# A change to a kernel

A Trainium2 kernel in Tile. Each change is traced through the code before it is run; then its result is given, and at the end why.

## The inputs

From the reference program:

~~~python
kernel_name = 'mk_gnn_resnorm_d4_gnn_r8_95ef42'
~~~

The reference program's inputs, by name, type and shape:

~~~text
x: float32 [12500, 128]
src: int32 [200000]
dst: int32 [200000]
edge_weight: float32 [200000]
L1_gnn_W_conv: float32 [128, 128]
L1_gnn_b_conv: float32 [128]
L1_gnn_gate_W: float32 [128, 64]
L1_gnn_gate_b: float32 [64]
L1_gnn_W1: float32 [64, 128, 256]
L1_gnn_b1: float32 [64, 256]
L1_gnn_W2: float32 [64, 256, 128]
L1_gnn_b2: float32 [64, 128]
L1_gnn_bn_gamma: float32 [128]
L1_gnn_bn_beta: float32 [128]
L3_gnn_W1: float32 [128, 128]
L3_gnn_b1: float32 [128]
L3_gnn_W2: float32 [128, 128]
L3_gnn_b2: float32 [128]
L3_gnn_Wres: float32 [128, 128]
L3_gnn_bres: float32 [128]
~~~

## The kernel

This version passes the check below. Parts that the changes do not touch are left out, as marked.

~~~python
from contextlib import ExitStack
import numpy as np
import concourse.bass as bass
import concourse.tile as tile
from concourse import mybir
from concourse._compat import with_exitstack
# ... lines 7 to 12 stand in the diff
AX = mybir.AxisListType
PSUM = bass.MemoryType.PSUM
DRAM = bass.MemoryType.DRAM
P = 128
N = 12500
D = 128
NT = 98
NP = NT * P
LAST = N - (NT - 1) * P
E = 200000
EC = 1564
EP = P * EC
NBLK = EP // P
NK = 13
NCH = NK * P
PAD = NP
W0 = D + 2
NE = 64
TOPK = 2
HID = 256
CAP = 2 * -(-N * TOPK // NE)
TT = 112
NTT = 7
SL = TT * NTT
DUMP = NE * SL
# ... lines 38 to 43 stand in the diff
    V, S, G, T, Y = nc.vector, nc.scalar, nc.gpsimd, nc.tensor, nc.sync
    const = ctx.enter_context(tc.tile_pool(name="const", bufs=1))
    dram = ctx.enter_context(tc.tile_pool(name="dram", bufs=1, space=DRAM))
    jp = const.tile([P, P], I32, name="jp")
    G.iota(jp, pattern=[[1, P]], base=0, channel_multiplier=-1)
    iota_i = const.tile([P, P], I32, name="iota_i")
    G.iota(iota_i, pattern=[[1, P]], base=0, channel_multiplier=0)
    iota = const.tile([P, P], F32, name="iota")
    V.tensor_copy(iota, iota_i)
    iota_b = const.tile([P, P], BF16, name="iota_b")
    V.tensor_copy(iota_b, iota_i)
    ident = const.tile([P, P], F32, name="ident")
    V.tensor_scalar(ident, jp, 0.0, None, op0=OP.is_equal)
    below = const.tile([P, P], F32, name="below")
    V.tensor_scalar(below, jp, 0.0, None, op0=OP.is_gt)
    below_b = const.tile([P, P], BF16, name="below_b")
    V.tensor_copy(below_b, below)
    ones = const.tile([P, P], F32, name="ones")
    V.memset(ones, 1.0)
    ones_b = const.tile([P, P], BF16, name="ones_b")
    V.memset(ones_b, 1.0)
    def column(name):
        t = const.tile([P, 1], F32, name="c_" + name)
        Y.dma_start(t, a[name].rearrange("(p o) -> p o", o=1))
        return t
    def row(name, n=D):
        t = const.tile([P, n], F32, name="r_" + name)
        Y.dma_start(t, a[name].partition_broadcast(P))
        return t
    def matrix(name, n=D):
        t = const.tile([P, n], F32, name="m_" + name)
        Y.dma_start(t, a[name])
        return t
# ... lines 77 to 82 stand in the diff
    odeg = const.tile([P, NT], F32, name="odeg")
    inv = const.tile([P, NT], F32, name="inv")
# ... lines 85 to 93 stand in the diff
        shape = list(v.shape)
        s = pool.tile(shape, F32, name=tag + "_s")
        r = pool.tile(shape, F32, name=tag + "_r")
        S.activation(s, v, AF.Sqrt)
        V.reciprocal(r, s)
        V.tensor_mul(r, r, v)
# ... lines 100 to 102 left out
    def newton_rsqrt(pool, v, tag):
        shape = list(v.shape)
        s = pool.tile(shape, F32, name=tag + "_s")
        r = pool.tile(shape, F32, name=tag + "_r")
        S.activation(s, v, AF.Sqrt)
# ... lines 108 to 110 left out
        V.tensor_scalar(s, s, -0.5, 1.5, op0=OP.mult, op1=OP.add)
        V.tensor_mul(r, r, s)
        return r
    def bc(v, n):
        return v[:, :, None].to_broadcast([P, v.shape[1], n])
    def layernorm(pool, z, o):
        g = z.shape[1]
        m = pool.tile([P, g], F32, name="ln_m")
        V.tensor_reduce(m, z, AX.X, OP.add)
        V.tensor_scalar_mul(m, m, -1.0 / D)
        zc = pool.tile([P, g, D], F32, name="ln_zc")
        V.tensor_tensor(zc, z, bc(m, D), OP.add)
        sq = pool.tile([P, g, D], F32, name="ln_sq")
        S.activation(sq, zc, AF.Square)
        v = pool.tile([P, g], F32, name="ln_v")
        V.tensor_reduce(v, sq, AX.X, OP.add)
        V.tensor_scalar(v, v, 1.0 / D, LN_EPS, op0=OP.mult, op1=OP.add)
        r = newton_rsqrt(pool, v, "ln")
        V.tensor_tensor(o, zc, bc(r, D), OP.mult)
    def node_rows(table, t0, t1):
        return table[t0 * P:t1 * P, :].rearrange("(t p) f -> p t f", p=P)
# ... lines 132 to 182 stand in the diff
        with tc.tile_pool(name=f"rank{i}", bufs=1) as rk, tc.tile_pool(name=f"rps{i}", bufs=1, space=PSUM) as rps:
            h = rk.tile([P, NB1], F32, name="h")
            V.tensor_sub(h[:, 0:NT], hv[:, 1:NT + 1], hv[:, 0:NT])
            V.tensor_scalar(h[:, NT:NB1], hv[:, NT:NB1], -1.0, float(EC), op0=OP.mult, op1=OP.add)
            b_ps = rps.tile([P, NB1], F32, name="b_ps")
            T.matmul(b_ps, below, h, start=True, stop=True)
            carry = rk.tile([P, NB1], F32, name="carry")
            V.tensor_tensor(carry, cum[:, 0:NB1], b_ps, OP.add)
            keep = rk.tile([P, NB1, KB], BF16, name="keep")
            V.memset(keep, 1.0)
            V.memset(keep[:, :, 0:1], 0.0)
            oh = rk.tile([P, NB1, KB], F32, name="oh")
            oh0 = rk.tile([P, NB1], F32, name="oh0")
            inc = rk.tile([P, NB1, KB], F32, name="inc")
            pos = rk.tile([P, KB], F32, name="pos")
            rows = packed[i].rearrange("r (j k) -> (r j) k", k=3)
            for c in range(0, EC, KB):
                V.tensor_tensor(oh, hi[:, None, c:c + KB].to_broadcast([P, NB1, KB]),
                                bc(iota[:, 0:NB1], KB), OP.is_equal)
                V.tensor_copy(oh0, oh[:, :, 0])
                V.tensor_add(oh[:, :, 0], oh[:, :, 0], carry)
                V.tensor_tensor_scan(inc.rearrange("p b k -> p (b k)"), keep.rearrange("p b k -> p (b k)"),
                                     oh.rearrange("p b k -> p (b k)"), 0.0, OP.mult, OP.add)
                V.tensor_copy(carry, inc[:, :, KB - 1])
                V.tensor_copy(oh[:, :, 0], oh0)
                V.tensor_mul(oh, oh, inc)
                V.tensor_reduce(pos, oh.rearrange("p b k -> p k b"), AX.X, OP.add)
                V.tensor_scalar_add(pos_i[:, c:c + KB], pos, -1.0)
                for k in range(c, c + KB):
                    st = G.indirect_dma_start(
                        out=rows, out_offset=bass.IndirectOffsetOnAxis(ap=pos_i[:, k:k + 1], axis=0),
                        in_=pack[:, k, :], in_offset=None)
# ... lines 215 to 229 stand in the diff
            V.tensor_scalar_min(row[:, k * P:(k + 1) * P], tp[:, 1 - key, :], float(NP - 1))
# ... lines 231 to 242 stand in the diff
        dst_i = pa.tile([P, EC], I32, name="dst_i")
        w_f = pa.tile([P, EC], F32, name="w_f", tag="spare")
        Y.dma_start(src_i, a["src"][0:EP].rearrange("(p c) -> p c", c=EC))
        S.dma_start(dst_i, a["dst"][0:EP].rearrange("(p c) -> p c", c=EC))
        Y.dma_start(w_f, a["edge_weight"].rearrange("(p c) -> p c", c=EC))
        V.memset(X[:, NT - 1, :], 0.0)
        for g in range(0, NT, GM):
            g1 = min(g + GM, NT - 1)
            Y.dma_start(X[:, g:g1, :], node_rows(a["x"], g, g1))
        Y.dma_start(X[:LAST, NT - 1, :], a["x"][(NT - 1) * P:N, :])
        pack = pa.tile([P, EC, 3], F32, name="pack")
        V.tensor_copy(pack[:, :, 0], src_i)
        V.tensor_copy(pack[:, :, 1], dst_i)
        S.copy(pack[:, :, 2], w_f)
        V.tensor_scalar(src_i, src_i, 7, None, op0=OP.logical_shift_right)
        s_hi = pa.tile([P, EC], BF16, name="s_hi")
        V.tensor_copy(s_hi, src_i)
        nxt_i = pa.tile([P, EC], I32, name="nxt_i", tag="spare")
        V.tensor_scalar(nxt_i, dst_i, P - 1, None, op0=OP.bitwise_and)
        V.tensor_copy(d_lo, nxt_i)
# ... lines 263 to 270 stand in the diff
                Y.dma_start(nxt_i, a["dst"][1:EP + 1].rearrange("(p c) -> p c", c=EC))
                V.tensor_scalar(nxt_i, nxt_i, 7, None, op0=OP.logical_shift_right)
                V.tensor_tensor(nxt_i, dst_i, nxt_i, OP.is_gt)
                V.tensor_reduce(hv[:, NT + 1:NT + 2], nxt_i, AX.X, OP.add)
# ... lines 275 to 285 stand in the diff
            S.activation(sq, X[:, g:g + GM, :], AF.Square)
            V.tensor_reduce(ss[:, g:g + GM], sq, AX.X, OP.add)
        sm = pa.tile([P, NT], F32, name="sm")
        V.tensor_scalar_max(sm, ss, EPS * EPS)
        un = newton_sqrt(pa, sm, "un")
        th = pa.tile([P, NT], F32, name="th")
        S.activation(th, un, AF.Tanh)
# ... lines 293 to 296 left out
        V.tensor_scalar(ss, ss, -1.0, 1.0, op0=OP.mult, op1=OP.add)
        V.tensor_scalar_max(ss, ss, EPS)
        V.reciprocal(ss, ss)
        V.tensor_scalar_mul(ss, ss, 2.0)
        V.tensor_mul(th, th, ss)
        V.tensor_scalar_add(ss, ss, -1.0)
        for g in range(0, NT, GM):
            tb = wk.tile([P, GM, D + 1], F32, name="tb")
# ... lines 305 to 359 stand in the diff
                    hi = hp.tile([P, 4, NT], BF16, name="hi")
                    V.tensor_tensor(hi, bc(d_hi[:, c0:c0 + 4], NT),
# ... lines 362 to 373 stand in the diff
        p = pool.tile([P, NT], F32, name="at_p")
        V.tensor_scalar_mul(p, u, 1.0 / 13.0)
        for k in (11, 9, 7, 5, 3):
            V.scalar_tensor_tensor(p, p, 1.0 / k, u, op0=OP.add, op1=OP.mult)
        V.scalar_tensor_tensor(p, p, 1.0, z, op0=OP.add, op1=OP.mult)
        q = pool.tile([P, NT], F32, name="at_q")
        V.tensor_scalar(q, z, -1.0, 1.0, op0=OP.mult, op1=OP.add)
        V.reciprocal(q, q)
        V.scalar_tensor_tensor(q, z, 1.0, q, op0=OP.add, op1=OP.mult)
        r = pool.tile([P, NT], F32, name=tag)
        S.activation(r, q, AF.Ln)
        V.tensor_scalar_mul(r, r, 0.5)
        V.tensor_sub(p, p, r)
        V.tensor_scalar(q, z, 0.25, None, op0=OP.is_lt)
# ... lines 388 to 392 left out
    with tc.tile_pool(name="f0", bufs=1) as pf, tc.tile_pool(name="f0w", bufs=2) as wk:
# ... lines 394 to 396 left out
        sg = pf.tile([P, NT], F32, name="sg")
        V.tensor_scalar(sg, den, 0.0, None, op0=OP.is_ge)
# ... lines 399 to 407 left out
            sq = wk.tile([P, GM, D], F32, name="sq0")
# ... lines 409 to 415 left out
        at = artanh(pf, z, "at1")
        sc = pf.tile([P, NT], F32, name="sc")
        S.activation(sc, at, AF.Tanh, scale=0.5)
# ... lines 419 to 425 left out
        at = artanh(pf, z, "at2")
        V.reciprocal(vn, vn)
        V.tensor_mul(at, at, vn)
        V.tensor_mul(sc, sc, at)
        dm = pf.tile([P, NT], F32, name="dm")
        V.tensor_scalar_max(dm, deg, 1.0)
        V.tensor_copy(inv, newton_rsqrt(pf, dm, "dm"))
        for g in range(0, NT, GM):
            zz = wk.tile([P, GM, D], F32, name="zz")
# ... lines 435 to 447 stand in the diff
    gate_b = row("L1_gnn_gate_b", NE)
    bn_g = row("L1_gnn_bn_gamma")
    bn_b = row("L1_gnn_bn_beta")
    m_w1 = matrix("L3_gnn_W1")
    m_w2 = matrix("L3_gnn_W2")
    m_wr = matrix("L3_gnn_Wres")
# ... lines 454 to 460 stand in the diff
        run = pm.tile([P, NE], F32, name="run")
        V.memset(run, 0.0)
        dump = pm.tile([P, NT, TOPK], F32, name="dump")
        dump_i = pm.tile([P, NT, TOPK], I32, name="dump_i")
        G.iota(dump_i.rearrange("p t k -> p (t k)"), pattern=[[P, NT * TOPK]], base=DUMP, channel_multiplier=1)
        V.tensor_copy(dump, dump_i)
        with tc.tile_pool(name="rt", bufs=2) as wk, tc.tile_pool(name="rtb", bufs=2, space=PSUM) as pb, \
                tc.tile_pool(name="rts", bufs=2, space=PSUM) as psm:
            iota_e = iota[:, None, 0:NE].to_broadcast([P, GM, NE])
            for t0 in range(0, NT, GM):
                acc = A3[:, t0:t0 + GM, 0:D]
                V.tensor_tensor(acc, acc, bc(inv[:, t0:t0 + GM], D), OP.mult)
                pt = pb.tile([P, 8, P], F32, name="pt")
                for i in range(GM):
                    T.transpose(pt[:, i, :], A3[:, t0 + i, 0:D], ident)
                aT = wk.tile([P, GM, P], F32, name="aT")
                S.copy(aT, pt[:, 0:GM, :])
                pn = pb.tile([P, 8, P], F32, name="pt")
                T.matmul(pn[:, 0:4, :], w_conv, aT[:, 0:4, :], start=True, stop=True)
                T.matmul(pn[:, 4:GM, :], w_conv, aT[:, 4:GM, :], start=True, stop=True)
# ... lines 481 to 493 left out
                hot = wk.tile([P, TOPK, GM, NE], F32, name="hot")
# ... lines 495 to 546 left out
        with tc.tile_pool(name="ex", bufs=3) as wk, tc.tile_pool(name="exb", bufs=2, space=PSUM) as pb, \
                tc.tile_pool(name="exh", bufs=2, space=PSUM) as ph_, tc.tile_pool(name="exc", bufs=1) as pc:
# ... lines 549 to 588 left out
        with tc.tile_pool(name="cm", bufs=12) as wk:
            for t in range(NT):
                for k in range(TOPK):
                    yk = wk.tile([P, D], F32, name="yk")
                    G.indirect_dma_start(out=yk, out_offset=None, in_=ybuf[:, :],
                                         in_offset=bass.IndirectOffsetOnAxis(ap=come[:, t, k:k + 1], axis=0))
                    o = A3[:, t, 0:D]
                    V.scalar_tensor_tensor(o, yk, gates[:, t, k:k + 1], o, op0=OP.mult, op1=OP.add)
    with tc.tile_pool(name="bn", bufs=1) as pf, tc.tile_pool(name="bnw", bufs=2) as wk, \
            tc.tile_pool(name="bnp", bufs=1, space=PSUM) as pp:
        def node_mean(get, name):
            ps = pp.tile([P, 4, D], F32, name=name + "_ps")
# ... lines 601 to 609 left out
        for g in range(0, NT, GM):
            zc = A3[:, g:g + GM, 0:D]
            V.tensor_tensor(zc, zc, mean[:, None, :].to_broadcast([P, GM, D]), OP.subtract)
        def squares(t, n, r):
            sq = wk.tile([P, 4, D], F32, name="bsq")
            S.activation(sq[:r, 0:n, :], A3[:r, t:t + n, 0:D], AF.Square)
# ... lines 616 to 620 left out
        inn = const.tile([P, NT], F32, name="inn")
        outn = const.tile([P, NT], F32, name="outn")
        for o, dg in ((inn, deg), (outn, odeg)):
            d1 = pf.tile([P, NT], F32, name="d1")
            V.tensor_scalar(d1, dg, 1.0, 1.0, op0=OP.add, op1=OP.max)
            V.tensor_copy(o, newton_rsqrt(pf, d1, "d1"))
        for g in range(0, NT, GM):
            zz = wk.tile([P, GM, D], F32, name="zz")
            V.tensor_tensor(zz, A3[:, g:g + GM, 0:D], mul[:, None, :].to_broadcast([P, GM, D]), OP.mult)
            V.tensor_tensor(zz, zz, bn_b[:, None, :].to_broadcast([P, GM, D]), OP.add)
            V.tensor_add(zz, zz, X[:, g:g + GM, :])
# ... lines 632 to 639 stand in the diff
            zz = wk.tile([P, GM, D], F32, name="zz")
            V.tensor_tensor(zz, xg, bc(inn[:, g:g + GM], D), OP.mult)
            V.tensor_tensor(zz, zz, A3[:, g:g + GM, 0:D], OP.add)
# ... lines 643 to 650 stand in the diff
        V.tensor_add(bias, r_b2, r_br)
        for t0 in range(0, NT, GM):
            xg = X[:, t0:t0 + GM, :]
            hg = A3[:, t0:t0 + GM, 0:D]
            V.tensor_tensor(hg, hg, xg, OP.add)
            both = []
            for name, get in (("h", lambda t: A3[:, t, 0:D]), ("x", lambda t: X[:, t, :])):
                pt = pp.tile([P, 8, P], F32, name="pt")
                for i in range(GM):
                    T.transpose(pt[:, i, :], get(t0 + i), ident)
                tT = wk.tile([P, GM, P], F32, name=name + "T")
                S.copy(tT, pt[:, 0:GM, :])
                both.append(tT)
            hT, xT = both
            pu = pp.tile([P, 8, P], F32, name="pt")
            T.matmul(pu[:, 0:4, :], m_w1, hT[:, 0:4, :], start=True, stop=True)
            T.matmul(pu[:, 4:GM, :], m_w1, hT[:, 4:GM, :], start=True, stop=True)
            uT = wk.tile([P, GM, P], F32, name="uT")
            S.activation(uT, pu[:, 0:GM, :], AF.Relu, bias=c_b1)
# ... lines 670 to 703 left out
~~~

## The check

Each version is built for the chip and then run in the instruction-level simulator with its race detector on. The run must end, and the outputs must be finite and agree with the reference within bounds. A version can fail by a data race, a semaphore race, a deadlock, NaN or inf, wrong values, a read of memory that it has not written, or a refusal by the build. The simulator fills memory that was never written with NaN and refuses most reads of bytes that still belong to an earlier tile. Tile gives a tile its slot at its first write; tiles of one tag take their slots in the order in which the code first writes them, while other ready work may be reordered; a deadlock over slots is found when the kernel is built.

## Change 1, to the kernel above

~~~diff
--- before.py
+++ after.py
@@ -7,6 +7,8 @@
 from concourse.bass import ds
 F32 = mybir.dt.float32
 BF16 = mybir.dt.bfloat16
+FP16 = mybir.dt.float16
+I16 = mybir.dt.int16
 I32 = mybir.dt.int32
 AF = mybir.ActivationFunctionType
 OP = mybir.AluOpType
@@ -38,6 +40,40 @@
 EPS = 1e-15
 LN_EPS = 1e-5
 GM = 7
+RB = 18
+NBLK0 = NT * RB + 2
+HT = 24
+HC = HT * P
+HB = 9
+NS = 7
+NKL = 7
+NL = NKL * P
+WC = 16
+NW = NL // WC
+WT = 4
+BANK = 512
+MAXC = 256
+def windows(nodes):
+    m = 200000.0 * nodes / N
+    out = []
+    for j in range(HB):
+        lo = hi = None
+        for q in range(int(4 * m) + 1):
+            x, y = q / 4.0, N * (q / 4.0 / m) ** 2
+            if x + 5.0 * x ** 0.5 <= P * j:
+                lo = y
+            if hi is None and x - 5.0 * x ** 0.5 >= P * (j + 1):
+                hi = y
+        lo = 0 if j == 0 else min(HC, int(lo // 64 * 64))
+        hi = HC if hi is None else min(HC, int(-(-hi // 64) * 64))
+        if lo == 0 and hi > BANK // 2:
+            hi = max(hi, BANK)
+        if hi - lo > 2048:
+            lo, hi = (lo + hi) // 2 // 64 * 64 - 1024, (lo + hi) // 2 // 64 * 64 + 1024
+        out.append((lo, hi))
+    return out
+WIN = windows(P)
+WIN_LAST = windows(LAST)
 @with_exitstack
 def gnn_kernel(ctx: ExitStack, tc: tile.TileContext, a, out: bass.AP):
     nc = tc.nc
@@ -77,6 +113,9 @@
     e_row = const.tile([P, NCH], I32, name="e_row")
     e_loc = const.tile([P, NCH], F32, name="e_loc")
     e_off = const.tile([1, NCH], I32, name="e_off")
+    l_slot = e_off[:, 0:NL]
+    l_base = e_off[:, NL:NL + NW]
+    fast_i = const.tile([P, 1], I32, name="fast_i")
     d_lo = const.tile([P, EC], BF16, name="d_lo")
     d_hi = const.tile([P, EC], BF16, name="d_hi")
     deg = const.tile([P, NT], F32, name="deg")
@@ -85,9 +124,12 @@
     xpool = ctx.enter_context(tc.tile_pool(name="x", bufs=1))
     X = xpool.tile([P, NT, D], F32, name="X")
     table0 = dram.tile([NP, D + 1], F32, name="table0")
-    tables = [dram.tile([NP, D], F32, name=f"table{i}") for i in (1, 2, 3)]
-    packed = [dram.tile([NBLK, 3 * P], F32, name=f"packed{i}") for i in (0, 1)]
+    tables = [dram.tile([NP, 3 * D], BF16, name=f"table{i}") for i in (1, 2, 3)]
+    packed = [dram.tile([n, 3 * P], F32, name=f"packed{i}") for i, n in ((0, NBLK0), (1, NBLK))]
     off_d = [dram.tile([NK, P], I32, name=f"off_d{i}") for i in (0, 1)]
+    slot_d = dram.tile([NKL, P], I32, name="slot_d")
+    base_d = dram.tile([NKL, P // WC], I32, name="base_d")
+    counts = dram.tile([NT, P, HC], BF16, name="counts")
     buf = dram.tile([DUMP + NT * TOPK * P, D], F32, name="buf")
     ybuf = dram.tile([DUMP, D], F32, name="ybuf")
     def newton_sqrt(pool, v, tag):
@@ -132,51 +174,78 @@
     def count_below(hi, hv, seen):
         for b in range(1, NT + 1):
             V.tensor_scalar(seen, hi, float(b), None, op0=OP.is_lt, op1=OP.add, accum_out=hv[:, b:b + 1])
-    def chunks(pool, pps, cum, i, off):
-        cum_i = pool.tile([P, NT + 2], I32, name=f"cum_i{i}")
-        V.tensor_copy(cum_i, cum)
-        first_i = pool.tile([P, NT], I32, name="first_i")
-        V.tensor_scalar(first_i, cum_i[:, 0:NT], 7, None, op0=OP.logical_shift_right)
-        last_i = pool.tile([P, NT], I32, name="last_i")
-        V.tensor_scalar_add(last_i, cum_i[:, 1:NT + 1], float(P - 1))
-        V.tensor_scalar(last_i, last_i, 7, None, op0=OP.logical_shift_right)
-        nb = pool.tile([P, NT], F32, name="nb")
-        V.tensor_tensor(nb, last_i, first_i, OP.subtract)
-        some = pool.tile([P, NT], F32, name="some")
-        V.tensor_tensor(some, cum[:, 1:NT + 1], cum[:, 0:NT], OP.is_gt)
+    def chunks(pool, pps, start, count, nblk, nk, keep=None):
+        s_i = pool.tile([P, NT], I32, name="ck_s")
+        V.tensor_copy(s_i, start)
+        first_i = pool.tile([P, NT], I32, name="ck_first")
+        V.tensor_scalar(first_i, s_i, 7, None, op0=OP.logical_shift_right)
+        last = pool.tile([P, NT], F32, name="ck_last")
+        V.tensor_tensor(last, start, count, OP.add)
+        V.tensor_scalar_add(last, last, float(P - 1))
+        V.tensor_copy(s_i, last)
+        V.tensor_scalar(s_i, s_i, 7, None, op0=OP.logical_shift_right)
+        nb = pool.tile([P, NT], F32, name="ck_nb")
+        V.tensor_tensor(nb, s_i, first_i, OP.subtract)
+        some = pool.tile([P, NT], F32, name="ck_some")
+        V.tensor_scalar(some, count, 0.0, None, op0=OP.is_gt)
         V.tensor_mul(nb, nb, some)
-        end = pool.tile([P, NT], F32, name="end")
+        if keep is not None:
+            V.tensor_mul(nb, nb, keep)
+        end = pool.tile([P, NT], F32, name="ck_end")
         V.tensor_tensor_scan(end, ones[:, 0:NT], nb, 0.0, OP.mult, OP.add)
-        shift = pool.tile([P, NT], F32, name="shift")
+        shift = pool.tile([P, NT], F32, name="ck_shift")
         V.tensor_sub(shift, nb, end)
         V.tensor_tensor(shift, shift, first_i, OP.add)
-        ci_i = pool.tile([P, NK], I32, name="ci_i")
+        ci_i = pool.tile([P, NK], I32, name="ck_ci_i")
         G.iota(ci_i, pattern=[[P, NK]], base=0, channel_multiplier=1)
-        ci = pool.tile([P, NK], F32, name="ci")
+        ci = pool.tile([P, NK], F32, name="ck_ci")
         V.tensor_copy(ci, ci_i)
-        cmpt = pool.tile([P, NK, NT], F32, name="cmpt")
-        V.tensor_tensor(cmpt, end[:, None, :].to_broadcast([P, NK, NT]), bc(ci, NT), OP.is_le)
-        tl = pool.tile([P, NK], F32, name=f"tl{i}")
-        V.tensor_reduce(tl, cmpt, AX.X, OP.add)
-        V.tensor_scalar_min(tl, tl, float(NT - 1))
-        V.tensor_tensor(cmpt, iota[:, None, 0:NT].to_broadcast([P, NK, NT]), bc(tl, NT), OP.is_equal)
-        V.tensor_tensor(cmpt, cmpt, shift[:, None, :].to_broadcast([P, NK, NT]), OP.mult)
-        blk = pool.tile([P, NK], F32, name="blk")
-        V.tensor_reduce(blk, cmpt, AX.X, OP.add)
-        V.tensor_add(blk, blk, ci)
-        V.tensor_scalar_min(blk, blk, float(NBLK - 1))
-        blk_i = pool.tile([P, NK], I32, name=f"blk_i{i}")
-        V.tensor_copy(blk_i, blk)
+        cmpt = pool.tile([P, NK, NT], F32, name="ck_cmpt")
+        V.tensor_tensor(cmpt[:, 0:nk], end[:, None, :].to_broadcast([P, nk, NT]), bc(ci[:, 0:nk], NT), OP.is_le)
+        tl = pool.tile([P, NK], F32, name="ck_tl")
+        V.tensor_reduce(tl[:, 0:nk], cmpt[:, 0:nk], AX.X, OP.add)
+        V.tensor_scalar_min(tl[:, 0:nk], tl[:, 0:nk], float(NT - 1))
+        V.tensor_tensor(cmpt[:, 0:nk], iota[:, None, 0:NT].to_broadcast([P, nk, NT]), bc(tl[:, 0:nk], NT),
+                        OP.is_equal)
+        V.tensor_tensor(cmpt[:, 0:nk], cmpt[:, 0:nk], shift[:, None, :].to_broadcast([P, nk, NT]), OP.mult)
+        blk = pool.tile([P, NK], F32, name="ck_blk")
+        V.tensor_reduce(blk[:, 0:nk], cmpt[:, 0:nk], AX.X, OP.add)
+        V.tensor_add(blk[:, 0:nk], blk[:, 0:nk], ci[:, 0:nk])
+        V.tensor_scalar_min(blk[:, 0:nk], blk[:, 0:nk], float(nblk - 1))
+        blk_i = pool.tile([P, NK], I32, name="ck_blk_i")
+        V.tensor_copy(blk_i[:, 0:nk], blk[:, 0:nk])
+        return tl, blk_i, end
+    def offsets(pool, pps, tl, width, i, off):
         to = pool.tile([P, NK], F32, name="to")
-        V.tensor_scalar_mul(to, tl, float(W0))
-        V.tensor_scalar_mul(tl, tl, float(P))
+        V.tensor_scalar_mul(to, tl, float(width))
         to_ps = pps.tile([NK, P], F32, name="to_ps")
         T.transpose(to_ps, to, ident)
         to_i = pool.tile([NK, P], I32, name="to_i")
         V.tensor_copy(to_i, to_ps)
         Y.dma_start(off_d[i], to_i)
         Y.dma_start(off, off_d[i].rearrange("k p -> (k p)").rearrange("(o c) -> o c", o=1))
-        return cum_i, tl, blk_i
+    def window_slots(pool, pps, tl, bad):
+        t_ps = pps.tile([NKL, P], F32, name="t_ps")
+        T.transpose(t_ps, tl[:, 0:NKL], ident)
+        t = pool.tile([NKL, P // WC, WC], F32, name="ws_t")
+        V.tensor_copy(t.rearrange("k w c -> k (w c)"), t_ps)
+        base = pool.tile([NKL, P // WC], F32, name="ws_base")
+        V.tensor_reduce(base, t, AX.X, OP.min)
+        V.tensor_scalar_min(base, base, float(NT - WT))
+        V.tensor_tensor(t, t, base[:, :, None].to_broadcast([NKL, P // WC, WC]), OP.subtract)
+        over = pool.tile([NKL, P], F32, name="ws_over")
+        V.tensor_scalar(over, t.rearrange("k w c -> k (w c)"), float(WT - 1), None, op0=OP.is_gt)
+        V.tensor_reduce(bad[0:NKL], over, AX.X, OP.add)
+        V.tensor_scalar(t, t, float(WT - 1), float(P), op0=OP.min, op1=OP.mult)
+        V.tensor_scalar_mul(base, base, float(P))
+        t_i = pool.tile([NKL, P], I32, name="ws_t_i")
+        V.tensor_copy(t_i, t.rearrange("k w c -> k (w c)"))
+        b_i = pool.tile([NKL, P // WC], I32, name="ws_b_i")
+        V.tensor_copy(b_i, base)
+        Y.dma_start(slot_d, t_i)
+        Y.dma_start(l_slot, slot_d.rearrange("k p -> (k p)").rearrange("(o c) -> o c", o=1))
+        Y.dma_start(base_d, b_i)
+        Y.dma_start(l_base, base_d.rearrange("k p -> (k p)").rearrange("(o c) -> o c", o=1))
     def rank_and_store(hi, hv, cum, pack, pos_i, i):
         KB = 17
         NB1 = NT + 1
@@ -215,15 +284,17 @@
                     if k:
                         tc.declare_no_dep(st.ins, group=f"rank{i}", reason="each edge has a row of its own")
                     tc.add_to_no_dep_group(f"rank{i}", st.ins)
-    def take_chunks(wk, pps, tl, blk_i, i, row, loc, wgt):
+    def take_chunks(pool, wk, pps, tl, blk_i, i, nk, row, loc, wgt):
         key = i
-        for k in range(NK):
+        n0 = pool.tile([P, NK], F32, name="tc_n0")
+        V.tensor_scalar_mul(n0[:, 0:nk], tl[:, 0:nk], float(P))
+        for k in range(nk):
             gt = wk.tile([P, 3 * P], F32, name="gt")
             G.indirect_dma_start(out=gt, out_offset=None, in_=packed[i][:, :],
                                  in_offset=bass.IndirectOffsetOnAxis(ap=blk_i[:, k:k + 1], axis=0))
             g3 = wk.tile([P, 3, P], F32, name="g3")
             V.tensor_copy(g3, gt.rearrange("p (j k) -> p k j", k=3))
-            V.tensor_scalar(g3[:, key, :], g3[:, key, :], tl[:, k:k + 1], None, op0=OP.subtract)
+            V.tensor_scalar(g3[:, key, :], g3[:, key, :], n0[:, k:k + 1], None, op0=OP.subtract)
             tp = pps.tile([P, 3, P], F32, name="tp", bufs=2)
             for j in range(3 if wgt is not None else 2):
                 T.transpose(tp[:, j, :], g3[:, j, :], ident)
@@ -231,12 +302,84 @@
             S.copy(loc[:, k * P:(k + 1) * P], tp[:, key, :])
             if wgt is not None:
                 S.copy(wgt[:, k * P:(k + 1) * P], tp[:, 2, :])
+    def count_edges(bad, cum):
+        with tc.tile_pool(name="ce", bufs=1) as pc, tc.tile_pool(name="cew", bufs=2) as wk, \
+                tc.tile_pool(name="ced", bufs=8) as dp, \
+                tc.tile_pool(name="cet", bufs=1, space=PSUM) as tp_, \
+                tc.tile_pool(name="ceb", bufs=5, space=PSUM) as bp:
+            hs = pc.tile([P, NT, HB], F32, name="hs")
+            hd = pc.tile([P, NT, HB], F32, name="hd")
+            for k in range(NT // NS):
+                gt = wk.tile([NS * RB, 3 * P], F32, name="ce_gt")
+                Y.dma_start(gt, packed[0][k * NS * RB:(k + 1) * NS * RB, :])
+                g2 = wk.tile([NS * RB, 2, P], F32, name="ce_g2")
+                V.tensor_copy(g2, gt.rearrange("p (j k) -> p k j", k=3)[:, 0:2, :])
+                tp = tp_.tile([P, 2, P], F32, name="ce_tp")
+                for j in range(2):
+                    T.transpose(tp[:, j, 0:NS * RB], g2[:, j, :], ident[:NS * RB, :NS * RB])
+                for j, o in ((0, hs), (1, hd)):
+                    S.copy(o[:, k * NS:(k + 1) * NS, :],
+                           tp[:, j, 0:NS * RB].rearrange("p (s b) -> p s b", b=RB)[:, :, 0:HB])
+            first_i = pc.tile([P, NT, HB], I32, name="ce_first_i")
+            G.iota(first_i, pattern=[[P, NT], [0, HB]], base=0, channel_multiplier=0)
+            first = pc.tile([P, NT, HB], F32, name="ce_first")
+            V.tensor_copy(first, first_i)
+            V.tensor_sub(hs, hs, first)
+            for j in range(HB):
+                for t, (lo, hi) in ((slice(0, NT - 1), WIN[j]), (slice(NT - 1, NT), WIN_LAST[j])):
+                    d, m = hd[:, t, j:j + 1], first[:, t, j:j + 1]
+                    V.tensor_scalar(m, d, float(lo), None, op0=OP.is_ge)
+                    V.scalar_tensor_tensor(m, d, float(hi), m, op0=OP.is_lt, op1=OP.mult)
+                    V.tensor_scalar_add(d, d, float(-lo))
+            found = pc.tile([P, 1], F32, name="found")
+            V.tensor_reduce(found, first.rearrange("p t b -> p (t b)"), AX.X, OP.add)
+            f_ps = tp_.tile([P, 1], F32, name="f_ps")
+            T.matmul(f_ps, ones, found, start=True, stop=True)
+            V.tensor_tensor(bad[:, 0:1], f_ps, cum[:, HT:HT + 1], OP.not_equal)
+            iota_h = pc.tile([P, 2048], FP16, name="iota_h")
+            ih_i = pc.tile([P, 2048], I16, name="ih_i")
+            G.iota(ih_i, pattern=[[1, 2048]], base=0, channel_multiplier=0)
+            V.tensor_copy(iota_h, ih_i)
+            out_ps = tp_.tile([P, NT], F32, name="out_ps")
+            for s in range(NT):
+                win = WIN_LAST if s == NT - 1 else WIN
+                used = [j for j in range(HB) if win[j][1] > win[j][0]]
+                at = wk.tile([P, HC], BF16, name="ce_at")
+                sel, to = {}, {}
+                for j in used:
+                    w = win[j][1] - win[j][0]
+                    sel[j] = dp.tile([P, P], BF16, name="ce_s", bufs=18)
+                    V.tensor_scalar(sel[j], iota_b, hs[:, s, j:j + 1], None, op0=OP.is_equal)
+                    to[j] = dp.tile([P, 2048], BF16, name="ce_d")
+                    V.tensor_scalar(to[j][:, 0:w], iota_h[:, 0:w], hd[:, s, j:j + 1], None, op0=OP.is_equal)
+                for j in range(HB):
+                    if j in used:
+                        T.matmul(out_ps[:, s:s + 1], sel[j], ones_b[:, 0:1], start=(j == used[0]), stop=(j == used[-1]))
+                for n in range(HC // BANK):
+                    c0, c1 = n * BANK, (n + 1) * BANK
+                    js = [j for j in used if win[j][0] < c1 and win[j][1] > c0]
+                    whole = [j for j in js if win[j][0] <= c0 and win[j][1] >= c1]
+                    js.remove(whole[0])
+                    js = [whole[0]] + js
+                    ps = bp.tile([P, BANK], F32, name="ce_ps")
+                    for j in js:
+                        a, b = max(win[j][0], c0), min(win[j][1], c1)
+                        T.matmul(ps[:, a - c0:b - c0], sel[j], to[j][:, a - win[j][0]:b - win[j][0]],
+                                 start=(j == js[0]), stop=(j == js[-1]))
+                    S.copy(at[:, c0:c1], ps)
+                Y.dma_start(counts[s], at)
+            many = pc.tile([P, NT], F32, name="many")
+            V.tensor_scalar(many, out_ps, float(MAXC), None, op0=OP.is_gt)
+            V.tensor_reduce(bad[:, 1:2], many, AX.X, OP.add)
     layer0 = ctx.enter_context(ExitStack())
     ep0 = layer0.enter_context(tc.tile_pool(name="edges0", bufs=1))
     s_row = ep0.tile([P, NCH], I32, name="s_row")
     s_loc = ep0.tile([P, NCH], F32, name="s_loc")
     s_w = ep0.tile([P, NCH], F32, name="s_w")
     s_off = ep0.tile([1, NCH], I32, name="s_off")
+    fits = ep0.tile([P, 1], F32, name="fits")
+    bad = ep0.tile([P, 8], F32, name="bad")
+    V.memset(bad, 0.0)
     with tc.tile_pool(name="ea", bufs=1) as pa, tc.tile_pool(name="eps", bufs=1, space=PSUM) as pps, \
             tc.tile_pool(name="l0p", bufs=2) as wk:
         src_i = pa.tile([P, EC], I32, name="src_i")
@@ -263,8 +406,13 @@
         V.tensor_scalar(dst_i, dst_i, 7, None, op0=OP.logical_shift_right)
         V.tensor_copy(d_hi, dst_i)
         seen = pa.tile([P, EC], BF16, name="seen")
-        info = []
-        for i, hi, off in ((0, s_hi, s_off), (1, d_hi, e_off)):
+        blank = pa.tile([P, P, 3], F32, name="blank")
+        V.memset(blank, float(PAD))
+        V.memset(blank[:, :, 2:3], 0.0)
+        for r in range(0, NBLK0, P):
+            n = min(P, NBLK0 - r)
+            Y.dma_start(packed[0][r:r + n, :], blank[:n].rearrange("p r k -> p (r k)"))
+        for i, hi in ((0, s_hi), (1, d_hi)):
             hv = pa.tile([P, NT + 2], F32, name=f"hv{i}")
             V.memset(hv, 0.0)
             if i == 1:
@@ -275,11 +423,22 @@
             count_below(hi, hv, seen)
             cum_ps = pps.tile([P, NT + 2], F32, name="cum_ps")
             T.matmul(cum_ps, ones, hv, start=True, stop=True)
-            cum = pa.tile([P, NT + 2], F32, name=f"cum{i}")
+            cum = ep0.tile([P, NT + 2], F32, name=f"cum{i}")
             V.tensor_copy(cum, cum_ps)
+            count = ep0.tile([P, NT], F32, name=f"count{i}")
+            V.tensor_sub(count, cum[:, 1:NT + 1], cum[:, 0:NT])
             if i == 0:
-                rank_and_store(hi, hv, cum, pack, src_i, 0)
-            info.append((hv, cum) + chunks(pa, pps, cum, i, off))
+                most = pa.tile([P, 1], F32, name="most")
+                V.tensor_reduce(most, count, AX.X, OP.max)
+                V.tensor_scalar(fits, most, float(RB * P), None, op0=OP.is_le)
+                own = pa.tile([P, NT + 1], F32, name="own")
+                V.tensor_scalar_mul(own, iota[:, 0:NT + 1], float(RB * P))
+                V.tensor_sub(own, own, cum[:, 0:NT + 1])
+                V.scalar_tensor_tensor(own, own, fits, cum[:, 0:NT + 1], op0=OP.mult, op1=OP.add)
+                rank_and_store(hi, hv, own, pack, src_i, 0)
+                tl, blk_i, _ = chunks(pa, pps, own[:, 0:NT], count, NBLK0, NK)
+                offsets(pa, pps, tl, W0, 0, s_off)
+                take_chunks(pa, wk, pps, tl, blk_i, 0, NK, s_row, s_loc, s_w)
         ss = pa.tile([P, NT], F32, name="ss")
         for g in range(0, NT, GM):
             sq = wk.tile([P, GM, D], F32, name="sq")
@@ -305,55 +464,69 @@
             V.tensor_tensor(tb[:, :, 0:D], X[:, g:g + GM, :], bc(th[:, g:g + GM], D), OP.mult)
             V.tensor_copy(tb[:, :, D:D + 1], ss[:, g:g + GM, None])
             Y.dma_start(node_rows(table0, g, g + GM), tb)
-        hv, cum, cum_i, _, _ = info[1]
-        ungrouped = nc.values_load(cum_i[0:1, NT + 1:NT + 2], min_val=0, max_val=EP)
+        ung_i = pa.tile([P, 1], I32, name="ung_i")
+        V.tensor_copy(ung_i, cum[:, NT + 1:NT + 2])
+        ungrouped = nc.values_load(ung_i[0:1, 0:1], min_val=0, max_val=EP)
         with tc.If(ungrouped > 0) as branch:
             rank_and_store(d_hi, hv, cum, pack, dst_i, 1)
         with branch.Else():
             Y.dma_start(packed[1].rearrange("r w -> (r w)").rearrange("(p x) -> p x", p=P),
                         pack.rearrange("p c k -> p (c k)"))
-        take_chunks(wk, pps, info[0][3], info[0][4], 0, s_row, s_loc, s_w)
-        take_chunks(wk, pps, info[1][3], info[1][4], 1, e_row, e_loc, None)
-    def edge_sums(ACC, table, row, loc, off, wgt=None):
-        weighted = wgt is not None
-        width = D + 1 if weighted else D
-        cols = W0 if weighted else D
+    count_edges(bad, cum)
+    with tc.tile_pool(name="eb", bufs=1) as pa, tc.tile_pool(name="ebp", bufs=1, space=PSUM) as pps, \
+            tc.tile_pool(name="ebw", bufs=2) as wk:
+        light = pa.tile([P, NT], F32, name="light")
+        V.tensor_scalar(light, iota[:, 0:NT], float(HT), None, op0=OP.is_ge)
+        tl, blk_i, end = chunks(pa, pps, cum[:, 0:NT], count, NBLK, NKL, keep=light)
+        window_slots(pa, pps, tl, bad[:, 2:3])
+        V.tensor_scalar(bad[:, 3:4], end[:, NT - 1:NT], float(NL), None, op0=OP.is_gt)
+        V.tensor_scalar(bad[:, 4:5], fits, -1.0, 1.0, op0=OP.mult, op1=OP.add)
+        bad_ps = pps.tile([P, 8], F32, name="bad_ps")
+        T.matmul(bad_ps, ones, bad, start=True, stop=True)
+        nbad = pa.tile([P, 1], F32, name="nbad")
+        V.tensor_reduce(nbad, bad_ps, AX.X, OP.add)
+        V.tensor_scalar(nbad, nbad, 0.0, None, op0=OP.is_equal)
+        V.tensor_copy(fast_i, nbad)
+        fast = nc.values_load(fast_i[0:1, 0:1], min_val=0, max_val=1)
+        with tc.If(fast > 0) as branch:
+            take_chunks(pa, wk, pps, tl, blk_i, 1, NKL, e_row, e_loc, None)
+        with branch.Else():
+            tl, blk_i, _ = chunks(pa, pps, cum[:, 0:NT], count, NBLK, NK)
+            offsets(pa, pps, tl, D, 1, e_off)
+            take_chunks(pa, wk, pps, tl, blk_i, 1, NK, e_row, e_loc, None)
+    def edge_sums0(ACC, table, row, loc, off, wgt):
         with tc.tile_pool(name="gat", bufs=16) as gp, tc.tile_pool(name="hot", bufs=4) as hp, \
                 tc.tile_pool(name="msg", bufs=1) as mp, tc.tile_pool(name="eps", bufs=6, space=PSUM) as ep, \
                 tc.tile_pool(name="ops", bufs=1, space=PSUM) as op_:
             V.memset(ACC, 0.0)
             NM = 8
-            if weighted:
-                ms = mp.tile([P, NM, W0], F32, name="ms")
-                V.memset(ms, 1.0)
-                step = 7 * D
-                zero = mp.tile([P, step], F32, name="zero")
-                V.memset(zero, 0.0)
-                bz = buf[0:DUMP, :].rearrange("(p r) f -> p (r f)", p=P)
-                for r in range(0, DUMP // P * D, step):
-                    Y.dma_start(bz[:, r:r + step], zero)
-                d_ps = op_.tile([P, NT], F32, name="d_ps")
+            ms = mp.tile([P, NM, W0], F32, name="ms")
+            V.memset(ms, 1.0)
+            step = 7 * D
+            zero = mp.tile([P, step], F32, name="zero")
+            V.memset(zero, 0.0)
+            bz = buf[0:DUMP, :].rearrange("(p r) f -> p (r f)", p=P)
+            for r in range(0, DUMP // P * D, step):
+                Y.dma_start(bz[:, r:r + step], zero)
+            d_ps = op_.tile([P, NT], F32, name="d_ps")
             for c0 in range(0, NCH, 4):
                 _, at = nc.values_load_multi_w_load_instructions(
                     off[0:1, c0:c0 + 4], engines=[mybir.EngineType.DVE], min_val=0, max_val=(NT - 1) * W0,
                     skip_runtime_bounds_check_because="clamped to the last node tile on the chip")
                 for i in range(4):
                     c = c0 + i
-                    g = gp.tile([P, width], F32, name="g")
+                    g = gp.tile([P, D + 1], F32, name="g")
                     G.indirect_dma_start(out=g, out_offset=None, in_=table[:, :],
                                          in_offset=bass.IndirectOffsetOnAxis(ap=row[:, c:c + 1], axis=0))
-                    if weighted:
-                        m = ms[:, c % NM, :]
-                        S.activation(m[:, 0:width], g, AF.Copy, scale=wgt[:, c:c + 1])
-                    else:
-                        m = g
+                    m = ms[:, c % NM, :]
+                    S.activation(m[:, 0:D + 1], g, AF.Copy, scale=wgt[:, c:c + 1])
                     oh = hp.tile([P, P], F32, name="oh")
                     V.tensor_scalar(oh, iota, loc[:, c:c + 1], None, op0=OP.is_equal)
-                    ps = ep.tile([P, cols], F32, name="ps")
+                    ps = ep.tile([P, W0], F32, name="ps")
                     T.matmul(ps, oh, m, start=True, stop=True)
-                    o = ACC[:, ds(at[i], cols)]
+                    o = ACC[:, ds(at[i], W0)]
                     V.tensor_tensor(o, o, ps, OP.add)
-                if weighted and c0 < EC:
+                if c0 < EC:
                     lo = hp.tile([P, 4, P], BF16, name="lo")
                     V.tensor_tensor(lo, bc(d_lo[:, c0:c0 + 4], P),
                                     iota_b[:, None, :].to_broadcast([P, 4, P]), OP.is_equal)
@@ -362,12 +535,109 @@
                                     iota_b[:, None, 0:NT].to_broadcast([P, 4, NT]), OP.is_equal)
                     for i in range(4):
                         T.matmul(d_ps, lo[:, i, :], hi[:, i, :], start=(c0 + i == 0), stop=(c0 + i == EC - 1))
-            if weighted:
-                V.tensor_copy(deg, d_ps)
+            V.tensor_copy(deg, d_ps)
+    def parts(pool, z):
+        g = z.shape[1]
+        t = pool.tile([P, g, 3, D], BF16, name="parts")
+        rest = pool.tile([P, g, D], F32, name="rest", tag="ln_sq")
+        S.copy(t[:, :, 0, :], z)
+        V.tensor_tensor(rest, z, t[:, :, 0, :], OP.subtract)
+        S.copy(t[:, :, 1, :], rest)
+        V.tensor_tensor(rest, rest, t[:, :, 1, :], OP.subtract)
+        S.copy(t[:, :, 2, :], rest)
+        return t.rearrange("p g k f -> p g (k f)")
+    def slow_sums(ACC, table):
+        with tc.tile_pool(name="sgat", bufs=16) as gp, tc.tile_pool(name="shot", bufs=4) as hp, \
+                tc.tile_pool(name="seps", bufs=6, space=PSUM) as ep:
+            V.memset(ACC, 0.0)
+            for c0 in range(0, NCH, 4):
+                _, at = nc.values_load_multi_w_load_instructions(
+                    e_off[0:1, c0:c0 + 4], engines=[mybir.EngineType.DVE], min_val=0, max_val=(NT - 1) * D,
+                    skip_runtime_bounds_check_because="clamped to the last node tile on the chip")
+                for i in range(4):
+                    c = c0 + i
+                    g = gp.tile([P, 3, D], BF16, name="sg")
+                    G.indirect_dma_start(out=g.rearrange("p k f -> p (k f)"), out_offset=None, in_=table[:, :],
+                                         in_offset=bass.IndirectOffsetOnAxis(ap=e_row[:, c:c + 1], axis=0))
+                    oh = hp.tile([P, P], BF16, name="soh")
+                    V.tensor_scalar(oh, iota_b, e_loc[:, c:c + 1], None, op0=OP.is_equal)
+                    ps = ep.tile([P, D], F32, name="sps")
+                    for k in range(3):
+                        T.matmul(ps, oh, g[:, k, :], start=(k == 0), stop=(k == 2))
+                    o = ACC[:, ds(at[i], D)]
+                    V.tensor_tensor(o, o, ps, OP.add)
+    def fast_sums(ACC, table):
+        ET = mybir.EngineType
+        with tc.tile_pool(name="fgat", bufs=8) as gp, tc.tile_pool(name="fhot", bufs=4) as hp, \
+                tc.tile_pool(name="fcnt", bufs=3) as cp, tc.tile_pool(name="fden", bufs=2) as dp, \
+                tc.tile_pool(name="feps", bufs=2, space=PSUM) as ep, \
+                tc.tile_pool(name="fdps", bufs=1, space=PSUM) as dps:
+            A2 = ACC.rearrange("p (t f) -> p t f", f=D)
+            nb = HC // BANK
+            zeros_b = dp.tile([P, BANK], BF16, name="zeros_b", bufs=1)
+            V.memset(zeros_b, 0.0)
+            V.memset(ACC[:, HC:], 0.0)
+            dense = [dps.tile([P, BANK], F32, name=f"dense{n}") for n in range(nb)]
+            def product(s):
+                a = cp.tile([P, HC], BF16, name="fc_a")
+                Y.dma_start(a, counts[s])
+                x = cp.tile([P, 3, D], BF16, name="fc_x")
+                Y.dma_start(x.rearrange("p k f -> p (k f)"), table[s * P:(s + 1) * P, :])
+                for k in range(3):
+                    for n in range(nb):
+                        T.matmul(dense[n], x[:, k, :], a[:, n * BANK:(n + 1) * BANK],
+                                 start=(s == 0 and k == 0), stop=(s == NT - 1 and k == 2))
+            with tc.manual_schedule(engines={ET.DVE, ET.PE, ET.Activation, ET.Pool}):
+                done = 0
+                for w in range(NW):
+                    c0 = w * WC
+                    g = []
+                    for q in range(WC // 4):
+                        g.append(gp.tile([P, 4, 3, D], BF16, name="fg"))
+                        for i in range(4):
+                            c = c0 + q * 4 + i
+                            G.indirect_dma_start(out=g[q][:, i].rearrange("p k f -> p (k f)"), out_offset=None,
+                                                 in_=table[:, :],
+                                                 in_offset=bass.IndirectOffsetOnAxis(ap=e_row[:, c:c + 1], axis=0))
+                    hot = hp.tile([P, WC, P], BF16, name="fh")
+                    for i in range(WC):
+                        V.tensor_scalar(hot[:, i, :], iota_b, e_loc[:, c0 + i:c0 + i + 1], None, op0=OP.is_equal)
+                    upto = min(NT, (w + 1) * 2)
+                    for s in range(done, upto):
+                        product(s)
+                    done = upto
+                    ps = ep.tile([P, WT * P], F32, name="fps")
+                    T.matmul(ps, zeros_b[:, 0:P], zeros_b, start=True, stop=False)
+                    for q in range(WC // 4):
+                        _, at = nc.values_load_multi_w_load_instructions(
+                            l_slot[0:1, c0 + q * 4:c0 + q * 4 + 4], engines=[ET.PE], min_val=0, max_val=(WT - 1) * P,
+                            skip_runtime_bounds_check_because="clamped to the window on the chip")
+                        for i in range(4):
+                            for k in range(3):
+                                T.matmul(ps[:, ds(at[i], P)], hot[:, q * 4 + i, :], g[q][:, i, k, :], start=False,
+                                         stop=(q == WC // 4 - 1 and i == 3 and k == 2))
+                    _, to = nc.values_load_multi_w_load_instructions(
+                        l_base[0:1, w:w + 1], engines=[ET.DVE], min_val=0, max_val=(NT - WT) * P,
+                        skip_runtime_bounds_check_because="clamped to the last window on the chip")
+                    o = ACC[:, ds(to[0], WT * P)]
+                    V.tensor_tensor(o, o, ps, OP.add)
+                for n in range(nb):
+                    t = dp.tile([P, BANK], F32, name="fd_t")
+                    S.copy(t, dense[n])
+                    ps = ep.tile([P, WT * P], F32, name="fps")
+                    for i in range(4):
+                        T.transpose(ps[:, i * P:(i + 1) * P], t[:, i * P:(i + 1) * P], ident)
+                    V.tensor_copy(ACC[:, n * BANK:(n + 1) * BANK], ps)
+    def edge_sums(ACC, table):
+        fast = nc.values_load(fast_i[0:1, 0:1], min_val=0, max_val=1)
+        with tc.If(fast > 0) as branch:
+            fast_sums(ACC, table)
+        with branch.Else():
+            slow_sums(ACC, table)
     acc0 = layer0.enter_context(tc.tile_pool(name="acc0", bufs=1))
     ACC = acc0.tile([P, NT * W0], F32, name="ACC0")
     A3 = ACC.rearrange("p (t f) -> p t f", f=W0)
-    edge_sums(ACC, table0, s_row, s_loc, s_off, s_w)
+    edge_sums0(ACC, table0, s_row, s_loc, s_off, s_w)
     def artanh(pool, z, tag):
         u = pool.tile([P, NT], F32, name="at_u")
         V.tensor_mul(u, z, z)
@@ -435,13 +705,13 @@
             V.tensor_tensor(zz, A3[:, g:g + GM, 0:D], bc(sc[:, g:g + GM], D), OP.mult)
             V.tensor_add(zz, zz, X[:, g:g + GM, :])
             layernorm(wk, zz, X[:, g:g + GM, :])
-            tb = wk.tile([P, GM, D], F32, name="tb1")
+            tb = wk.tile([P, GM, D], F32, name="tb1", tag="sq0")
             V.tensor_tensor(tb, X[:, g:g + GM, :], bc(inv[:, g:g + GM], D), OP.mult)
-            Y.dma_start(node_rows(tables[0], g, g + GM), tb)
+            Y.dma_start(node_rows(tables[0], g, g + GM), parts(wk, tb))
     layer0.close()
     accp = ctx.enter_context(tc.tile_pool(name="acc", bufs=1))
-    ACC = accp.tile([P, NT * W0], F32, name="ACC")
-    A3 = ACC.rearrange("p (t f) -> p t f", f=W0)
+    ACC = accp.tile([P, NT * D], F32, name="ACC")
+    A3 = ACC.rearrange("p (t f) -> p t f", f=D)
     w_conv = matrix("L1_gnn_W_conv")
     b_conv = column("L1_gnn_b_conv")
     gate_w = matrix("L1_gnn_gate_W", NE)
@@ -454,7 +724,7 @@
     c_b1 = column("L3_gnn_b1")
     r_b2 = row("L3_gnn_b2")
     r_br = row("L3_gnn_bres")
-    edge_sums(ACC, tables[0], e_row, e_loc, e_off)
+    edge_sums(ACC, tables[0])
     with tc.tile_pool(name="moe", bufs=1) as pm:
         gates = pm.tile([P, NT, TOPK], F32, name="gates")
         come = pm.tile([P, NT, TOPK], I32, name="come")
@@ -632,8 +902,8 @@
             layernorm(wk, zz, X[:, g:g + GM, :])
             tb = wk.tile([P, GM, D], F32, name="tb2")
             V.tensor_tensor(tb, X[:, g:g + GM, :], bc(inn[:, g:g + GM], D), OP.mult)
-            Y.dma_start(node_rows(tables[1], g, g + GM), tb)
-    edge_sums(ACC, tables[1], e_row, e_loc, e_off)
+            Y.dma_start(node_rows(tables[1], g, g + GM), parts(wk, tb))
+    edge_sums(ACC, tables[1])
     with tc.tile_pool(name="f2w", bufs=2) as wk:
         for g in range(0, NT, GM):
             xg = X[:, g:g + GM, :]
@@ -643,8 +913,8 @@
             V.tensor_tensor(zz, zz, bc(outn[:, g:g + GM], D), OP.mult)
             V.tensor_add(zz, zz, xg)
             layernorm(wk, zz, xg)
-            Y.dma_start(node_rows(tables[2], g, g + GM), xg)
-    edge_sums(ACC, tables[2], e_row, e_loc, e_off)
+            Y.dma_start(node_rows(tables[2], g, g + GM), parts(wk, xg))
+    edge_sums(ACC, tables[2])
     with tc.tile_pool(name="f3", bufs=1) as pf, tc.tile_pool(name="f3w", bufs=2) as wk, \
             tc.tile_pool(name="f3p", bufs=4, space=PSUM) as pp:
         bias = pf.tile([P, D], F32, name="bias")
~~~

### Trace

1. Hunks in order.
- New dtypes. Constants RB=18, NBLK0=1766, HC=3072, HB=9, NL=896, NW=56, BANK=512. `windows`.
- `e_off` gets views `l_slot` (0:896) and `l_base` (896:952). New `fast_i`. Tables become bf16 [NP, 384]. `packed[0]` has 1766 rows. New DRAM tiles `slot_d`, `base_d`, `counts`.
- `chunks` is split, and `offsets` and `window_slots` are added. `take_chunks` gets `n0` and `nk`.
- `count_edges` is new. `blank` fills `packed[0]`, and `own` gives each source tile its own 18 blocks.
- An `eb` stage picks fast or slow.
- `edge_sums0`, `parts`, `slow_sums`, `fast_sums` are new. ACC narrows to D, and tb1 takes tag `sq0`.

2. Windows. `js.remove(whole[0])` throws if a bank has no whole window. With m=2048, y is about 0.00298x². The ranges are j0 (0,128), j1 (0,512) after the widening, j2 (64,768), j3 (256,1216), j4 (448,1856), j5 (768,2560), j6 (1216,3072), j7 (1664,3072), j8 about (2240,3072). Banks 0 to 5 have whole windows j1, j3, j4, j5, j5, j6.
For the last tile m=1344: j0 (0,512), j1 (0,896), j2 (192,1728), j3 trimmed to (704,2752), j4 (1152,3072). Banks 0 to 5 get j0, j2, j2, j3, j3, j4. Every bank has one, and no width exceeds 2048, so `to[j][:, 0:w]` stays in its tile and fp16 holds 0..2047 exactly.

3. `packed[0]`. If `fits`, `own` = b*2304. Tile 98 (the pads) starts at 225792. 192 pads end at 225984, below 1766*128=226048. Values stay below 2^24. The blank loop covers rows 0..1663, then `n = min(P, 1766-1664)` = 102. Unwritten places thus hold PAD, PAD, 0. Could a scatter land before the blank? The first scatter depends on the blank DMAs. `declare_no_dep` names only the rank group, and later scatters follow on the Pool queue, which has waited by then.
Chunks: the sum of ceil(count/128) is at most about 1562.5+98, below 1664.

4. `count_edges` loading. k=13 reads rows 1638..1763 into 126 partitions. The transpose yields [128,126], viewed (s b) with b=18, blocks 0:9 kept. `hs` minus 128s is the local source. PSUM: `ce_tp`, `f_ps`, `out_ps` take 3 banks, `ce_ps` 5, total 8.

5. Slots: up to nine `to[j]` are written per s, but `ced` has 8 buffers. Does that deadlock? to[8] needs one of to[0] to to[7] released. to[0] is read only by bank 0's matmul, whose partners are j 0..4. Matmuls ahead of it on PE are the `out_ps` ones, needing sel[0..8]; sel[8] is written before to[8] and `ce_s` has 18 slots. So PE reaches bank 0 without to[8] and frees to[0]. For s+1, to[0] needs one more slot released; the old to[1] is last read in bank 0 as well. Bank 0's `ps` is freed by `S.copy`. No cycle appears; this part is outside the manual schedule.

6. Accumulation in `ce_ps`: a whole window goes first with start=True and writes all 512 columns, then the other ones add. `out_ps` columns share a bank; a later column's start clears bits, not data, and the earlier column's group is complete. Counts up to 256 are exact in bf16; more sets `bad[:, 1:2]`. Missed edges set `bad[:, 0:1]` through `not_equal` with cum[HT].

7. Light chunks. `keep=light` gives end=0 for tiles 0..23, so tl is at least 24. About 100,850 light edges give 788+74, near 862, within 896. Later trips clamp to tile 97, whose foreign or padded edges have local values outside 0..127. Around t=97 a tile has 8 to 9 chunks, so 16 chunks touch at most 3 to 4 tiles; `over` catches more. Excess takes the slow branch.
`window_slots`: `tl[:, 0:NKL]` is fully written; the transpose is [7,128]; base is [7,8], 56 values = NW. In `offsets` all 13 columns are written, as NK is passed each time. `bad` is memset over 8 columns before the matmul.

8. Names moved: `cum`, `count` and `hv` after the loop are those of i=1, and `cum`, `count` live in `ep0`. `tl, blk_i` for i=0 are consumed inside the loop. In Else, `chunks` rewrites `ck_*` slots read in If; the branches are separate units and the old values are not needed there.

9. `fast_sums`. PSUM: 6 dense banks plus `fps` times 2 = 8. First trip: w=0 gathers 16 columns, `product(0)`, `product(1)`; w=48 ends at min(98, 98); w=55 adds no product. All 98 s are done before `S.copy(t, dense[n])`. The dense start holds only at s=0, k=0 and writes the full bank.
Does `start=False` with a register offset meet clear bits or stale data? `T.matmul(ps, zeros_b[:, 0:P], zeros_b, start=True...)` writes zero to all 512 columns and sets their bits; dense groups use other banks. Slots are at most 3*128, so it stays in the bank. ACC slice: base at most 94*128, plus 512 = 12544, exactly the end.
Columns HC and up are memset; 0..3071 are written by six copies; bases start at 24*128=3072. No column is left unwritten.
In-order engines: `fg` has 8 slots, 4 per trip; w=2's gathers wait for w=0's matmuls, which depend on earlier Pool, DVE and SP work. `fps` w=2 waits for DVE's add of w=0, placed earlier than DVE's w=2 work. Counts DMAs are on SP with 3 slots. No cycle.

10. Orientation. x [src, feat] as lhsT, a [src, dst] moving: dense is [feat, dst]; four F32 transposes give [dst, feat] for tiles 4n..4n+3. Hot [edge, node] times g [edge, feat] gives [node, feat]. Three bf16 parts keep about 24 bits; PSUM is fp32.

11. Space. Fast stage: const 36864, X 50176, ACC 50176 = 137216; `fgat` 24576, `fhot` 16384, `fcnt` 20736, `fden` 5120: total 204032, below about 212,800 by about 8,800. `count_edges`: about 115 KB plus 22.8, 17.4, 4.6 and 32.8 KB, near 193 KB.
`f0`: const 36864 with the later constants, X 50176, `ep0` 28352, ACC0 50976, `f0w` 2*(4*3584+5376+128)=39680: 206048, leaving about 7 KB for [P, NT] tiles of 416 bytes. Several lines of that stage are left out, so the total cannot be formed; the `tag="sq0"` sharing limits the growth there.

12. Weighing. The ninth `to` tile in eight slots and the missing-whole-window case both close. The riskiest new access is the register-offset accumulation into `ps`, closed by the zero matmul over the full bank. What remains is space in `f0` and builder acceptance of the manual schedule, neither shown to fail. The forecast is a pass.

Verdict before the run: it passes the check (chance of passing: 73 in 100).

### Result

The version deadlocked.

~~~text
DeadlockException: Deadlock detected!
Tile ck_tl_20394 (needed by I-20395, InstTensorReduce from kernel.py::206) is waiting for a slot of tag 'ck_tl' (without tag= or offset=, a tile's tag is its name) of pool 'eb' (bufs=1); all of that tag's slots are held by ck_tl_20228.
If the tiles on a line above must be live at the same time, raise bufs= for their tag or give some of them another tag.
  line 970, in kernel: with tile.TileContext(nc) as tc:
~~~

## Trying a fix

`ck_tl_20394` waits at the first `V.tensor_reduce` of `chunks`; `ck_tl_20228` holds the only slot of that tag in pool `eb` (`bufs=1`). The holder comes from the call with `keep=light`. Its `tl` is last read by `take_chunks` under `tc.If(fast > 0)`, so its release follows that conditional. The second `chunks` call stands in `branch.Else()`, inside the same conditional, and needs the slot before the conditional can end. Step 8 reasoned from values and overlooked the slot. `blk_i` would meet the same wait under `ck_blk_i`; `ck_s` or `ck_end` have no reader in the If. A repair can give the Else slots of its own. Pools opened there serve both tags, and also `tc_n0`, `gt`, `g3` and `tp`, which both branches write.

~~~diff
--- before.py
+++ after.py
@@ -492,7 +492,9 @@
             take_chunks(pa, wk, pps, tl, blk_i, 1, NKL, e_row, e_loc, None)
         with branch.Else():
-            tl, blk_i, _ = chunks(pa, pps, cum[:, 0:NT], count, NBLK, NK)
-            offsets(pa, pps, tl, D, 1, e_off)
-            take_chunks(pa, wk, pps, tl, blk_i, 1, NK, e_row, e_loc, None)
+            with tc.tile_pool(name="ec", bufs=1) as pe, tc.tile_pool(name="ecp", bufs=1, space=PSUM) as pse, \
+                    tc.tile_pool(name="ecw", bufs=2) as wke:
+                tl, blk_i, _ = chunks(pe, pse, cum[:, 0:NT], count, NBLK, NK)
+                offsets(pe, pse, tl, D, 1, e_off)
+                take_chunks(pe, wke, pse, tl, blk_i, 1, NK, e_row, e_loc, None)
     def edge_sums0(ACC, table, row, loc, off, wgt):
         with tc.tile_pool(name="gat", bufs=16) as gp, tc.tile_pool(name="hot", bufs=4) as hp, \
~~~

The Else no longer asks pool `eb` for a slot that the If still holds. PSUM needs four banks outside (`t_ps`, `bad_ps`, two `tp`) and three inside (`to_ps`, two `tp`), seven of eight. The new SBUF pools add about 15 KB to a stage near 131 KB. The larger risk is a fault that this build error hid: the manual schedule of `fast_sums`. Chance of passing: 72 in 100.

The patched version passed the check.

The run confirms that the version with pools `ec`, `ecp` and `ecw` builds and passes; it was not run on a chip. The patch cures the fault for the check and gives up no printed part of the change, only memory inside the Else. No run tested separate slots for `tc_n0`, `gt`, `g3` and `tp` alone, so their need is not proven. Other tags for the Else's `ck_tl` and `ck_blk_i` would be another place to mend.

## Why change 1 failed

The deciding rule is Tile's slot rule: a tile is released only after all its accessors, and a conditional is scheduled as one unit, here the If together with its Else.

Before the change, `chunks` ran outside any conditional and `take_chunks` followed after it. The tiles kept for later had a tag for each `i`, such as `tl{i}` and `blk_i{i}`. The Else of `tc.If(ungrouped > 0)` held one `Y.dma_start` and allocated no tile, so it asked for no slot.

On a chip. The build stops while the instructions are being ordered, so no program exists and nothing reaches a chip.

The trace in hindsight. Step 8 went wrong. It saw the exact place, "In Else, `chunks` rewrites `ck_*` slots read in If", and closed it with "the branches are separate units and the old values are not needed there". That treats the two branches as alternatives at run time. Slots are assigned while both branches are being scheduled, whichever branch would run.

The printed code gave three facts: `eb` has bufs=1, the outer `tl` is passed to `take_chunks` inside the If, and `chunks(pa, ...)` in the Else takes the same tags from `pa`. `fast_sums` and `slow_sums` showed the contrast, since each opens its own pools within its branch.

Steps 5 and 9 looked for slot cycles only in `count_edges` and `fast_sums`. Step 12 then named `f0` space and the manual schedule as the remaining risks, and left this place out. The patched version passed with both of those unchanged.

To carry over. Where a branch of a conditional allocates from a pool opened outside it, check each tag against its bufs: if an earlier tile of that tag holds the last slot and is still accessed in the other branch or after the conditional, the branch may wait for it for ever, even though only one branch runs.
